# A change to a kernel

A Trainium2 kernel in raw Bass. Each change is traced through the code before it is run; then its result is given, and at the end why.

## The inputs

The reference program's inputs, by name, type and shape:

~~~text
x: float32 [32, 128, 128]
ctx_1024: float32 [32, 128, 128]
g_xattn: float32 [4]
g_ffn: float32 [4]
L0_xattn_Wq: float32 [128, 1024]
L0_xattn_bq: float32 [1024]
L0_xattn_Wk: float32 [128, 1024]
L0_xattn_bk: float32 [1024]
L0_xattn_Wv: float32 [128, 1024]
L0_xattn_bv: float32 [1024]
L0_xattn_Wo: float32 [1024, 128]
L0_xattn_bo: float32 [128]
L0_ffn_gate_w: float32 [8, 128]
L0_ffn_w1: float32 [8, 128, 128]
L0_ffn_b1: float32 [8, 128]
L0_ffn_w2: float32 [8, 128, 128]
L0_ffn_b2: float32 [8, 128]
L0_ffn_w3: float32 [8, 128, 128]
L0_ffn_b3: float32 [8, 128]
L0_ffn_sw1: float32 [256, 128]
L0_ffn_sw2: float32 [256, 128]
L0_ffn_sw3: float32 [128, 256]
L1_xattn_igate_kernel: float32 [384, 4]
L1_xattn_igate_bias: float32 [4]
L1_xattn_fgate_kernel: float32 [384, 4]
L1_xattn_fgate_bias: float32 [4]
L1_xattn_rms_scale: float32 [32]
L1_ffn_gate_w: float32 [8, 128]
L1_ffn_lb_bias: float32 [8]
L1_ffn_expert_gate_w: float32 [8, 64, 128]
L1_ffn_expert_up_w: float32 [8, 64, 128]
L1_ffn_expert_down_w: float32 [8, 128, 64]
L1_ffn_shared_gate_w: float32 [128, 128]
L1_ffn_shared_up_w: float32 [128, 128]
L1_ffn_shared_down_w: float32 [128, 128]
L2_xattn_ln_m_g: float32 [128]
L2_xattn_ln_m_b: float32 [128]
L2_xattn_ln_l_g: float32 [128]
L2_xattn_ln_l_b: float32 [128]
L2_xattn_Wq: float32 [128, 1024]
L2_xattn_Wkv: float32 [128, 2048]
L2_xattn_Wout: float32 [1024, 128]
L2_ffn_router_w: float32 [8, 128]
L2_ffn_router_b: float32 [8]
L2_ffn_fc1_w: float32 [8, 512, 128]
L2_ffn_fc1_b: float32 [8, 512]
L2_ffn_fc2_w: float32 [8, 128, 512]
L2_ffn_fc2_b: float32 [8, 128]
L2_ffn_layer_scale: float32 [8, 128]
L3_xattn_Wq: float32 [128, 128]
L3_xattn_Wk: float32 [128, 128]
L3_ffn_ln1_weight: float32 [128]
L3_ffn_ln1_bias: float32 [128]
L3_ffn_ln2_weight: float32 [128]
L3_ffn_ln2_bias: float32 [128]
L3_ffn_qkv_weight: float32 [192, 128]
L3_ffn_proj_weight: float32 [128, 128]
L3_ffn_router_weight: float32 [128, 8]
L3_ffn_moe_w1: float32 [8, 128, 256]
L3_ffn_moe_w2: float32 [8, 256, 128]
~~~

## The kernel

This version passes the check below. Parts that the changes do not touch are left out, as marked.

~~~python
from contextlib import ExitStack
import numpy as np
import concourse.bass as bass
from concourse import mybir
F32 = mybir.dt.float32
BF16 = mybir.dt.bfloat16
ALU = mybir.AluOpType
ACT = mybir.ActivationFunctionType
AX = mybir.AxisListType
ds = bass.ds
P = 128
NB = 32
D = 128
G4 = 4
NG = NB // G4
E = 8
BANK = 512
LN_EPS = 1e-5
class Chain:
    def __init__(self, eng, sem, base=0):
        self.eng, self.sem, self.base, self.n = eng, sem, base, 0
    def __call__(self, ins):
        ins.then_inc(self.sem, 1)
        self.n += 1
        self.eng.wait_ge(self.sem, self.base + self.n)
    def steps(self, n):
        assert self.n == n, (self.n, n)
def wait_apart(eng, sem):
    eng.sem_inc(sem, 1)
def per_row(ap, n):
    return ap.unsqueeze(2).to_broadcast([ap.shape[0], ap.shape[1], n])
def per_group(ap, n):
    return ap.unsqueeze(1).to_broadcast([ap.shape[0], n, ap.shape[1]])
# ... lines 34 to 36 left out
    def __init__(self, held):
        self.sems, self.held = [], held
class Space:
    def __init__(self, nc, ctx, name, k=None):
        self.nc, self.ctx, self.name = nc, ctx, name
        self.sem_ctx = ctx
        if k is not None:
            self.sem_ctx = k.finals.enter_context(ExitStack())
            k.stages.append(Stage(self.sem_ctx))
            self.stage = k.stages[-1]
    def sb(self, name, shape, dt=F32):
        return self.ctx.enter_context(self.nc.sbuf_tensor(f"{self.name}_{name}", shape, dt))
    def ps(self, name, shape, dt=F32):
        return self.ctx.enter_context(self.nc.psum_tensor(f"{self.name}_{name}_ps", shape, dt))
    def sem(self, name):
        sem = self.sem_ctx.enter_context(self.nc.semaphore(f"{self.name}_{name}"))
        if self.sem_ctx is not self.ctx:
            self.stage.sems.append(sem)
        return sem
# ... lines 56 to 60 left out
    last = k.stages[0].sems
    @block.sync
    def _(sp):
        for sem in last:
            sp.sem_clear(sem)
class Fetched:
    def __init__(self, s, k, name):
        k.fetches.append(self)
        self.arrived, self.loads, self.started = s.sem(f"{name}_weights"), [], False
# ... lines 70 to 74 left out
        for tile, src in self.loads:
            eng.dma_start(tile, src).then_inc(self.arrived, 16)
    def wait(self, eng):
        eng.wait_ge(self.arrived, 16 * len(self.loads))
class KeysAhead:
    def __init__(self, s, k, tiles, banks, slots):
        self.k, self.tiles, self.banks = k, tiles, banks
        self.kept = [s.sb(f"keys_kept{i}", [P, BANK]) for i in range(slots)]
        self.projected, self.taken = s.sem("keys_projected"), s.sem("keys_taken")
        self.stored = [s.sem(f"keys_stored{i}") for i in range(slots)]
# ... lines 85 to 110 left out
    def part(start, *shape, arena=arena):
        size = int(np.prod(shape))
        letters = "abc"[:len(shape)]
        flat = arena[:, start:start + size]
        if len(shape) == 1:
            return flat
        names = " ".join(letters)
        return flat.rearrange(f"p ({names}) -> p {names}", **dict(zip(letters, shape)))
# ... lines 119 to 125 left out
    f.w1, f.w2, f.w3 = (f.add(part(i * E * P, E, P, arena=arena2), d[f"L0_w{i + 1}T"]) for i in range(3))
    f.sw1, f.sw2, f.sw3 = (f.add(part((3 * E + 2 * i) * P, 2, P, arena=arena2), d[f"L0_sw{i + 1}T"]) for i in range(3))
    f.b1, f.b2, f.b3 = (f.add(s.sb(f"l0f_b{i}", [P, E])[:, :], d[f"L0_b{i}T"]) for i in (1, 2, 3))
# ... lines 129 to 139 left out
    f.w1, f.w2 = (f.add(part(E * D + i * E * 4 * P, E, 4, P), d[f"L2_w{i + 1}T"]) for i in range(2))
    f.scale_all = f.add(part(0, E, D), d["L2_ffn_layer_scale"].partition_broadcast(P))
    f.b1 = f.add(s.sb("l2f_b1", [P, E, 4])[:, :, :], d["L2_b1T"])
    f.scale8 = f.add(s.sb("l2f_scale8", [E, D])[:, :], d["L2_ffn_layer_scale"])
    f.bias8 = f.add(s.sb("l2f_bias8", [E, D])[:, :], d["L2_ffn_fc2_b"])
    f.router_bias = f.add(s.sb("l2f_router_bias", [P, E])[:, :], d["L2_ffn_router_b"].partition_broadcast(P))
# ... lines 146 to 153 left out
    f.w1, f.w2 = (f.add(part(E * D + i * E * 4 * P, E, 2, P), d[f"L3_w{i + 1}T"]) for i in range(2))
# ... lines 155 to 158 left out
    f.rows = f.add(part(0, NB, D), d["ctx"].rearrange("b p d -> p b d"))
def normalise(nc, k, name, source="x", twice=False, gain=None, shift=None, gate_w=None, logits=None, arriving=None,
              fetch=(), gains=None, attended=None):
    with ExitStack() as ctx:
        s = Space(nc, ctx, name, k)
        raw = {"x": k.x, "rows": k.rows}[source]
        stats = s.sb("stats", [P, NB, 6])
        mean, var, dif, rstd, rstd2, veps, veps2, shift_by = (s.sb(n, [P, NB]) for n in (
            "mean", "var", "dif", "rstd", "rstd2", "veps", "veps2", "shift_by"))
        halves = [slice(0, NB // 2), slice(NB // 2, NB)]
        powers = 2 if twice else 1
        scale = rstd2 if twice else rstd
# ... lines 171 to 175 left out
        BANKS = 4
        turned_ps = [s.ps(f"turned{i}", [P, BANK]) for i in range(BANKS)]
        logit_ps = [s.ps(f"logit{i}", [P, BANK]) for i in range(2)]
# ... lines 179 to 270 left out
                def route(g):
                    pe.wait_ge(evacuated, g + 1)
                    for t in range(g * G4, (g + 1) * G4):
                        at = t % (NB // 2)
                        ins = pe.matmul(logit_ps[t // (NB // 2)][:, at * E:(at + 1) * E], k.cols[:, t * P:(t + 1) * P],
                                        gate_w, start=True, stop=True)
                    ins.then_inc(logit_mm, 1)
# ... lines 278 to 346 left out
def normalise_measured(nc, k, name, twice=False, gain=None, shift=None, keep_rows=False, gate_w=None, columns=None,
# ... lines 348 to 350 left out
    with ExitStack() as ctx:
        s = Space(nc, ctx, name, k)
        mean, var, dif, scale, veps, shift_by = (s.sb(n, [P, NB]) for n in ("mean", "var", "dif", "scale", "veps", "shift_by"))
        parts = [slice(i, i + 2 * G4) for i in range(0, NB, 2 * G4)]
# ... lines 355 to 357 left out
        BANKS = 4
        WARM = 0 if gate_w is None else 24
        turned_ps = [s.ps(f"turned{i}", [P, BANK]) for i in range(BANKS)]
        logit_ps = [s.ps(f"logit{i}", [P, BANK]) for i in range(2)]
        warm_ps = s.ps("warm", [P, BANK])
        (chain, veps_ready, rstd_ready, scale_ready, normed, act_normed, turned, evacuated, logit_mm, logit_out) = (
            s.sem(n) for n in ("chain", "veps_ready", "rstd_ready", "scale_ready", "normed", "act_normed", "turned",
                               "evacuated", "logit_mm", "logit_out"))
# ... lines 366 to 418 left out
                def route(g):
                    pe.wait_ge(evacuated, g + 1)
                    for t in range(g * G4, (g + 1) * G4):
                        at = t % (NB // 2)
                        ins = pe.matmul(logit_ps[t // (NB // 2)][:, at * E:(at + 1) * E], columns[:, t * P:(t + 1) * P],
                                        gate_w, start=True, stop=True)
                    ins.then_inc(logit_mm, 1)
# ... lines 426 to 470 left out
def l0_attention(nc, k):
    H, DK = 16, 64
    C = H * DK // P
    SC = 1.0 / DK ** 0.5
    BODY, LAST_LAG = 2, 2
    LOOPS = (NB - 1 - LAST_LAG) // BODY
# ... lines 477 to 480 left out
        two = range(2)
# ... lines 482 to 490 left out
        score = [s.ps(f"score{i}", [P, BANK]) for i in range(4)]
# ... lines 492 to 502 left out
        def wait(eng, sem, q, per_tile, value):
            n = q * (BODY * per_tile) + value
            if not isinstance(q, int) or n >= 1:
                eng.wait_ge(sem, n)
        def schedule(eng, steps):
            def run(q, c):
                for step, behind in steps:
                    if not isinstance(q, int) or 0 <= q * BODY + c - behind < NB:
                        step(q, c - behind)
            for c in range(-1, LAST_LAG):
                run(0, c)
            with eng.Fori(0, LOOPS) as q:
                for c in range(LAST_LAG, LAST_LAG + BODY):
                    run(q, c)
            for c in range(LAST_LAG, NB + LAST_LAG - LOOPS * BODY):
                run(LOOPS, c)
        def tile(q, c):
            return (q * BODY + c) % NB
# ... lines 521 to 590 left out
                def exps(half):
                    def run(q, c):
                        for g in (2 * half, 2 * half + 1):
                            wait(act, nm_ready, q, 4, 4 * c + g + 1)
                            for h, chunk, i, p0 in heads(g):
                                act.activation(probs[c % 2][:, h, :], score[g][:, i * P:(i + 1) * P], ACT.Exp,
                                               bias=nm[:, h:h + 1], accum_out=sums[c % 2][:, h:h + 1]
                                               ).then_inc(probs_done, 1)
                    return run
                def take_output(half):
                    def run(q, c):
                        wait(act, av_mm, q, 2, 2 * c + half + 1)
                        act.activation(oT[:, 4 * half:4 * half + 4, :],
                                       av_ps[half][:, :].rearrange("p (c n) -> p c n", c=4), ACT.Copy).then_inc(o_ready, 1)
# ... lines 605 to 633 left out
                    def run(q, c):
                        for g in (2 * half, 2 * half + 1):
                            first = 8 * half + g % 2
                            wait(dve, s_mm, q, 4, 4 * c + g + 1)
                            dve.tensor_reduce(nm[:, first:first + 7:2], score[g][:, :].rearrange("p (h n) -> p h n", h=4),
                                              AX.X, ALU.max, negate=True).then_inc(nm_ready, 1)
                    return run
                def take_values(half):
                    def run(q, c):
                        wait(dve, v_mm, q, 2, 2 * c + half + 1)
                        dve.tensor_tensor(v[c % 2][:, 8 * half:8 * half + 8, :],
                                          proj[half][:, :].rearrange("p (h n) -> p h n", h=8),
                                          bv[:, half * BANK:(half + 1) * BANK].rearrange("p (h n) -> p h n", h=8),
                                          ALU.add).then_inc(v_out, 1)
# ... lines 648 to 672 left out
    for i, src in enumerate((p, rest)):
# ... lines 674 to 684 left out
        p, work, eq, mask = (s.sb(n, [P, NB, E]) for n in ("p", "work", "eq", "mask"))
        sel = [s.sb(f"sel{i}", [P, NB, E]) for i in range(2)]
        best = [s.sb(f"best{i}", [P, NB]) for i in range(2)]
        red = s.sb("red", [P, NB])
        turned_ps = [s.ps(f"turned{i}", [P, BANK]) for i in range(8)]
        rows = s.sb("rows", [E, NB * P])
        chain, shifted, exped, mask_ready, turned, taken = (s.sem(n) for n in (
            "chain", "shifted", "exped", "mask_ready", "turned", "taken"))
# ... lines 693 to 736 left out
        w1, w2, w3, sw1, sw2, sw3, b1, b2, b3 = w.w1, w.w2, w.w3, w.sw1, w.sw2, w.sw3, w.b1, w.b2, w.b3
        two = range(2)
# ... lines 739 to 923 left out
def l1_gates(nc, k):
    NH = 4
    with ExitStack() as ctx:
# ... lines 927 to 935 left out
        stats = s.sb("stats", [P, NB, 6])
        mean, dif, var, rstd = (s.sb(n, [P, NB]) for n in ("mean", "dif", "var", "rstd"))
        STAGES, HALF = 4, NB // 2
        normed = [s.sb(f"normed{i}", [P, G4, D]) for i in range(STAGES)]
        turned_ps = ps[2:6]
        (measured, moments, mean_ready, var_ready, rstd_ready, rows_ready, rows_turned, cols_ready) = (s.sem(n) for n in (
            "measured", "moments", "mean_ready", "var_ready", "rstd_ready", "rows_ready", "rows_turned", "cols_ready"))
        (joined, loaded, gate_mm, gate_out, spread, chain, sized, softened, ready, turned, copied) = (
            s.sem(n) for n in ("joined", "loaded", "gate_mm", "gate_out", "spread", "chain", "sized", "softened", "ready",
                               "turned", "copied"))
# ... lines 946 to 994 left out
                def take_cols(g):
                    act.wait_ge(rows_turned, g + 1)
                    act.activation(k.ctx_normed[:, g * G4:(g + 1) * G4, :],
                                   turned_ps[g % STAGES][:, :].rearrange("p (t s) -> p t s", t=G4), ACT.Identity,
                                   scale=norms[:, 0:1], bias=norms[:, 1:2]).then_inc(cols_ready, 1)
# ... lines 1000 to 1068 left out
def l1_attention(nc, k):
    NH, HD = 4, 32
    SC = HD ** -0.5
    PAIRS = NB // 2
    with ExitStack() as ctx:
        s = Space(nc, ctx, "l1a", k)
        two = range(2)
        v_all = s.sb("v_all", [P, NB, NH, HD + 1])
        RING = 4
# ... lines 1078 to 1121 left out
                def keep(job):
                    wait_kept(sp, job)
                    sp.dma_start(k.kv_ahead[job // 2, job % 2], kept[job % SLOTS][:, :]).then_inc(kept_out[job % SLOTS], 16)
# ... lines 1125 to 1309 left out
def l1_route(nc, k):
    with ExitStack() as ctx:
        s = Space(nc, ctx, "l1r", k)
        rows = s.sb("rows", [E, NB * P])
        p, rest, eq, mask = (s.sb(n, [P, NB, E]) for n in ("p", "rest", "eq", "mask"))
        sel = [s.sb(f"sel{i}", [P, NB, E]) for i in range(2)]
        best = [s.sb(f"best{i}", [P, NB]) for i in range(2)]
        red = s.sb("red", [P, NB])
        part = s.sb("part", [P, 2, E])
        total = s.sb("total", [P, 2, E])
        TURNS = 6
        turned_ps = [s.ps(f"turned{i}", [P, BANK]) for i in range(TURNS)]
        sum_ps = s.ps("sum", [P, BANK])
        chain, biased, squashed, mask_ready, part_ready, turned, summed, used, act_used = (s.sem(n) for n in (
            "chain", "biased", "squashed", "mask_ready", "part_ready", "turned", "summed", "used", "act_used"))
# ... lines 1325 to 1383 left out
def l1_mixture(nc, k):
    PAIRS, NC, RING = E // 2, E // 2 + 1, 4
    with ExitStack() as ctx:
# ... lines 1387 to 1389 left out
        two = range(2)
        hidden = [s.sb(f"hidden{i}", [P, NC, BANK]) for i in two]
        chosen = [s.sb(f"chosen{i}", [P, BANK]) for i in range(RING)]
        gate = [s.sb(f"gate{i}", [P, BANK]) for i in range(3)]
        g_ps, u_ps, y_ps, keys_ps = ([s.ps(f"{n}{i}", [P, BANK]) for i in two] for n in ("g", "u", "y", "keys"))
        keys = KeysAhead(s, k, range(NB), keys_ps, 4)
# ... lines 1396 to 1398 left out
        with nc.Block() as block:
# ... lines 1400 to 1479 left out
            def _(dve):
# ... lines 1481 to 1485 left out
                def add(g):
# ... lines 1487 to 1491 left out
                    for t in range(g * G4, (g + 1) * G4):
                        dve.bn_stats(k.stats[:, t, :], k.x[:, t, :]).then_inc(k.measured, 1)
                for g in range(NG):
                    for c in range(NC):
# ... lines 1496 to 1504 left out
                                          ).then_inc(multiplied, 1)
# ... lines 1506 to 1519 stand in the diff
        w = k.l2w_w
# ... lines 1521 to 1524 left out
        probs = [[s.sb(f"probs{i}{a}", [P, Q4, KV]) for a in two] for i in two]
# ... lines 1526 to 1536 stand in the diff
             "v_ready", "x_done", "nm_ready", "probs_done", "inv_ready", "scaled", "t_ready", "o_ready"))
        def wait(eng, sem, q, per_round, value, most=None):
            n = q * int(BODY * per_round) + value
            if isinstance(q, int) and most is not None:
# ... lines 1541 to 1558 stand in the diff
            return lambda q, c: step(q, c, a)
        def tile(q, c):
            return (q + c // 2) % NB
        def own_of(q, c):
            return k.cols[:, ds(tile(q, c) * P, P)]
        with nc.Block() as block:
# ... lines 1565 to 1578 left out
            def _(pool):
                def scale(q, c, a):
                    wait(pool, inv_ready, q, 2, 2 * c + a + 1)
                    p = probs[c % 2][a]
                    pool.tensor_tensor(p[:, :, :], p[:, :, :],
                                       per_row(inv[c % 2][a][:, :, :].rearrange("p i o -> p (i o)"), KV), ALU.mult
                                       ).then_inc(scaled, 1)
                def place_tile(q, c):
# ... lines 1587 to 1593 stand in the diff
                def scores(q, c):
                    wait(pe, q_ready, q, 1, c + 1)
                    wait(pe, k_ready, q, 2, 2 * (c + 1))
                    wait(pe, k_loaded[c % 2], q, 8, 16 * (c // 2 + 1))
                    for a in two:
                        wait(pe, probs_done, q, H8, H8 * (c - 1) + 4 * (a + 1))
                        for i in two:
                            for odd in two:
                                rows = slice(DK * odd, DK * odd + DK)
# ... lines 1603 to 1606 left out
                def apply(q, c):
                    wait(pe, p0_ready, q, 2, 2 * (c + 1))
                    wait(pe, p1_ready, q, 2, 2 * (c + 1))
                    wait(pe, v_ready, q, 2, 2 * (c + 1))
# ... lines 1611 to 1620 left out
                def keys(q, c, a):
                    if a == 0:
# ... lines 1623 to 1628 stand in the diff
                                        start=True, stop=True)
                    ins.then_inc(k_mm, 1)
                def queries(q, c):
                    wait(pe, p1_ready, q, 2, 2 * (c - 2))
                    for i in range(4):
                        chunk = 4 * (c % 2) + i
# ... lines 1635 to 1637 left out
                def turn_probs(q, c, a):
                    wait(pe, scaled, q, 2, 2 * c + a + 1)
                    for j in two:
# ... lines 1641 to 1648 left out
                        for h in range(Q4):
                            ins = pe.transpose(side[j][:, h * P:(h + 1) * P], probs[c % 2][a][:, h, j * P:(j + 1) * P],
                                               k.ident[:, :])
                        ins.then_inc(p_mm, 1)
                def values(q, c, a):
                    if a == 0:
                        if last(q, c):
                            wait(pe, v_ready, q, 2, 2 * c)
                        else:
                            wait(pe, k_ready, q, 2, 2 * (c + 3))
                        wait(pe, t_ready, q, TILE, c // 2 + 1)
                    else:
                        wait(pe, v_ready, q, 2, 2 * c + 1)
# ... lines 1662 to 1664 left out
                def output(q, c):
                    wait(pe, o_ready, q, 1, c + 1)
                    wait(pe, p0_ready, q, 2, 2 * (c + 2), most=2 * ROUNDS)
                    if isinstance(q, int) and q * BODY + c == ROUNDS - 1:
                        wait(pe, x_done, q, 1, c)
                    for i in range(4):
# ... lines 1671 to 1677 stand in the diff
            def _(act):
                def exps(a, odd):
                    def run(q, c):
                        wait(act, nm_ready, q, 4, 4 * c + 2 * a + odd + 1)
                        wait(act, p_mm, q, 4, 4 * (c - 2) + 2 * (a + 1))
                        for i in two:
                            act.activation(probs[c % 2][a][:, 2 * i + odd, :], s_ps[a][odd][:, i * KV:(i + 1) * KV], ACT.Exp,
                                           bias=nm[c % 2][a][:, i, odd:odd + 1],
                                           accum_out=sums[c % 2][a][:, i, odd:odd + 1]).then_inc(probs_done, 1)
                    return run
                def take_keys(q, c, a):
                    wait(act, k_mm, q, 2, 2 * c + a + 1)
                    wait(act, s_mm, q, 4, 4 * (c - 2) + 2 * (a + 1))
                    act.activation(kT[c % 2][:, 1, 2 * a:2 * a + 2, :], side[2 * a][:, 0:2 * P].rearrange("p (i s) -> p i s", i=2),
                                   ACT.Copy).then_inc(k_ready, 1)
                def take_p(q, c, a):
# ... lines 1694 to 1697 left out
                def take_output(q, c):
                    wait(act, av_mm, q, 1, c + 1)
# ... lines 1700 to 1707 stand in the diff
                    for a in two:
                        for odd in two:
                            wait(dve, s_mm, q, 4, 4 * c + 2 * a + odd + 1)
                            dve.tensor_reduce(nm[c % 2][a][:, :, odd:odd + 1].rearrange("p i o -> p (i o)"),
                                              s_ps[a][odd][:, :].rearrange("p (i s) -> p i s", i=2),
                                              AX.X, ALU.max, negate=True).then_inc(nm_ready, 1)
                def take_queries(q, c):
# ... lines 1715 to 1718 left out
                def take_p(q, c, a):
# ... lines 1720 to 1723 left out
                def take_values(q, c, a):
                    wait(dve, v_mm, q, 2, 2 * c + a + 1)
                    wait(dve, av_mm, q, 1, c - 1)
                    dve.tensor_copy(v[c % 2][:, 1, Q4 * a:Q4 * a + Q4, :].rearrange("p h d -> p (h d)"), side[2][:, 0:Q4 * DK]
                                    ).then_inc(v_ready, 1)
                def invert(q, c, a):
                    wait(dve, probs_done, q, H8, H8 * c + 4 * (a + 1))
                    dve.reciprocal(inv[c % 2][a][:, :, :], sums[c % 2][a][:, :, :]).then_inc(inv_ready, 1)
                def add_output(q, c):
                    wait(dve, y_mm, q, 1, c + 1)
                    wait(dve, x_done, q, 1, c)
                    xt = k.x[:, ds(tile(q, c), 1), :].rearrange("p o d -> p (o d)")
                    dve.scalar_tensor_tensor(out=xt, in0=side[0][:, 0:D], scalar=k.tg[:, 2:3], in1=xt,
# ... lines 1737 to 1748 stand in the diff
        w1, w2 = w.w1, w.w2
# ... lines 1750 to 1752 left out
        p, rest, eq = (s.sb(n, [P, NB, E]) for n in ("p", "rest", "eq"))
        sel = [s.sb(f"sel{i}", [P, NB, E]) for i in range(2)]
        best = [s.sb(f"best{i}", [P, NB]) for i in range(2)]
        red = s.sb("red", [P, NB])
        queued = s.sb("queued", [P, NB, E])
        carry, total, until, place = (s.sb(n, [P, E, NB]) for n in ("carry", "total", "until", "place"))
# ... lines 1759 to 1761 left out
        (chain, filled, shifted, exped, queue_ready, counted, h_mm, act_done, o_mm, added, stored) = (s.sem(n) for n in (
# ... lines 1763 to 1882 left out
def l3_attention(nc, k):
    H, DA, ROUNDS = 16, 8, 4
    Q4, NQ = 4, 4
    SC = DA ** -0.5
    BODY = 4
    LAST_LAG = 3
    AHEAD = 4
    FIRST = BODY
    LOOPS = (NB - AHEAD - FIRST) // BODY
    GT = 2
    NGT, WIDE, GROUP = NB // GT, GT * P, 1 / GT
    CHUNKS, EX = 4, E // GT
    PARTS = 2
    ADDS = EX
    LOWEST = -3e38
    with ExitStack() as ctx:
# ... lines 1899 to 1905 stand in the diff
        qT, kT = s.sb("qT", [P, P]), [s.sb(f"kT{i}", [P, Q4, P]) for i in two]
        score = [s.sb(f"score{i}", [P, H, P]) for i in range(4)]
        work = s.sb("work", [P, H, P])
# ... lines 1909 to 1922 left out
        stats = s.sb("stats", [P, GT, 6])
        dif, both, spread, mean, rstd, shift = (s.sb(n, [P, GT]) for n in (
            "dif", "both", "spread", "mean", "rstd", "shift"))
        normed = s.sb("normed", [P, GT, D])
        def spare(tile, start, *shape):
            flat = tile[:, :, :].rearrange("p h s -> p (h s)")[:, start:start + int(np.prod(shape))]
            names = "abc"[:len(shape)]
# ... lines 1930 to 1941 stand in the diff
        s_ps = [s.ps(f"s{i}", [P, BANK]) for i in two]
# ... lines 1943 to 1947 left out
        (filled, v_ready, q_mm, q_ready, s_mm, s_ready, found, nm_ready, probs_done, compared,
# ... lines 1949 to 1956 stand in the diff
             "bias_mm", "bias_ready", "base_step", "measured", "norm_step", "norm_done", "turned", "cols_ready"))
        FINDS = (2 * ROUNDS - 1) * H
        BASE_STEPS, NORM_STEPS = 3, 10
        def wait(eng, sem, q, per_element, value):
            n = q * int(BODY * per_element) + value
            if not isinstance(q, int) or n >= 1:
                eng.wait_ge(sem, n)
        def schedule(eng, steps, loops=LOOPS, first=-AHEAD):
            def run(q, c):
                for step, behind in steps:
                    if not isinstance(q, int) or 0 <= q * BODY + c - behind < NB:
                        step(q, c - behind)
# ... lines 1969 to 1976 left out
        def tile(q, c):
            return (q * BODY + c) % NB
# ... lines 1979 to 1990 left out
        with nc.Block() as block:
# ... lines 1992 to 2100 left out
            def _(pe):
# ... lines 2102 to 2151 left out
                def turn_weights(q, g):
                    wait(pe, w_staged, q, GROUP, g + 1)
                    wait(pe, cols_ready, q, GROUP, g - 1)
# ... lines 2155 to 2158 left out
                def bias_rows(q, g):
                    wait(pe, wT_ready, q, GROUP, g + 1)
                    wait(pe, cols_ready, q, GROUP, g)
# ... lines 2162 to 2165 left out
                def turn_rows(q, g):
# ... lines 2167 to 2170 left out
                    for j in range(GT):
                        ins = pe.transpose(misc_ps[:, j * P:(j + 1) * P], normed[:, j, :], k.ident[:, :])
# ... lines 2173 to 2180 stand in the diff
                output(0, 0, 1)
# ... lines 2182 to 2185 left out
                schedule(pe, [(for_part(output, 0), 1 - AHEAD), (for_part(hide, 0), -AHEAD), (for_part(hide, 1), -AHEAD),
# ... lines 2187 to 2193 left out
                              (for_part(apply, 2), 2), (for_part(turn_probs, 3), 2), (in_group(turn_weights, 0), -AHEAD),
                              (for_part(apply, 3), 2), (for_part(scores, 2), -1)], first=2 - AHEAD)
            @block.scalar
# ... lines 2197 to 2204 stand in the diff
                def take_p(q, c, n):
# ... lines 2206 to 2209 left out
                def take_y(q, u, x):
                    wait(act, o_mm, q, PARTS, PARTS * u + x + 1)
# ... lines 2212 to 2214 left out
                    for n in range(2 * GT):
                        e = expert(u, 2 * x + n // GT)
                        ins = act.activation(y[x][:, n, :], output_bank(u, x)[:, n * D:(n + 1) * D], ACT.Copy,
                                             scale=w_stage[u // GT % 2][:, n % GT, e:e + 1])
                    ins.then_inc(y_ready, 1)
                def exps(q, c, n):
                    if n == 0:
                        wait(act, nm_ready, q, 1, c + 1)
                        wait(act, p_mm, q, NQ, NQ * (c - 1))
                    for h in range(Q4 * n, Q4 * n + Q4):
                        ins = act.activation(probs[c % 2][:, h, :], score[c % 4][:, h, :], ACT.Exp,
                                             bias=nm[c % 2][:, h:h + 1]).then_inc(probs_done, 1)
# ... lines 2227 to 2281 left out
            def _(dve):
# ... lines 2283 to 2309 stand in the diff
                    return ps[:, :].rearrange("p (l e) -> p e l", e=E)
                link(dve.tensor_copy(total, by_expert(total_ps)))
# ... lines 2312 to 2316 left out
                for i in two:
                    kept = place[:, :, i * NB:(i + 1) * NB].rearrange("p e t -> p t e")
                    dve.tensor_tensor(sel[i], queued[:, i, :, :], kept, ALU.mult).then_inc(chain, 1)
                link.n += 2
                dve.wait_ge(chain, link.n)
                for i in two:
                    dve.tensor_tensor(sel[i], sel[i], per_row(best[i], E), ALU.mult).then_inc(chain, 1)
                link.n += 2
                dve.wait_ge(chain, link.n)
                link(dve.tensor_tensor(sel[0], sel[0], sel[1], ALU.add))
                dve.tensor_scalar(k.weight[:, :, :], sel[0], k.tg[:, 6:7], None, ALU.mult).then_inc(routed, 1)
# ... lines 2328 to 2363 left out
def l3_block_attention(nc, k):
    H, GK, R, HD, S, PJ = 16, 4, 4, 8, NB, 4
    SC = HD ** -0.5
    BODY = 4
# ... lines 2368 to 2371 left out
        two = range(2)
# ... lines 2373 to 2380 left out
        score = [s.sb(f"score{i}", [P, H, S]) for i in two]
# ... lines 2382 to 2400 left out
        def wait(eng, sem, q, per_n, value):
            n = q * (BODY * per_n) + value
            if not isinstance(q, int) or n >= 1:
                eng.wait_ge(sem, n)
        def schedule(eng, steps, between=None):
# ... lines 2406 to 2536 left out
                def exps(q, c):
                    wait(act, shifted, q, 1, c + 1)
                    act.activation(score[c % 2][:, :, :], score[c % 2][:, :, :], ACT.Exp).then_inc(exped, 1)
# ... lines 2540 to 2589 left out
def program(nc, d, out, first=0, last=99):
    with ExitStack() as ctx:
# ... lines 2592 to 2597 left out
        k.rows = s.sb("rows", [P, NB, D])
        k.cols = s.sb("cols", [P, NB * P])
        k.tg = s.sb("tg", [P, 8])
        k.ident, k.lower, k.upto, k.ones = (s.sb(n, [P, P]) for n in ("ident", "lower", "upto", "ones"))
        k.neg_half = s.sb("neg_half", [P, NB])
# ... lines 2603 to 2608 stand in the diff
        k.neg_top = nc.dram_tensor("neg_top", (P, P), F32, kind="Internal").ap()
        k.code_rows = nc.dram_tensor("code_rows", (E, NB * P), F32, kind="Internal").ap()
# ... lines 2611 to 2615 left out
        k.waited_pe, k.waited_pool, k.waited_dve = (s.sem(f"waited_{n}") for n in ("pe", "pool", "dve"))
        k.measured = s.sem("measured")
# ... lines 2618 to 2621 left out
        layers = [
            lambda: (normalise(nc, k, "n0a", arriving=k.x_in, fetch=(k.l0a_w, k.l0f_w, k.l1f_w, k.l1r_w, k.l2n_w, k.l3a_w, k.l3b_w)), l0_attention(nc, k)),
            lambda: (normalise_measured(nc, k, "n0f", fetch=(k.ctx_v_w,), keep_rows=True, gate_w=k.gates_w[:, 0, :], logits=k.logits),
                     l0_route(nc, k), l0_mixture(nc, k)),
            lambda: (normalise_measured(nc, k, "n1a", fetch=(k.ctx_cols_w, k.l2w_w)), l1_cross(nc, k)),
# ... lines 2627 to 2634 stand in the diff
            layer()
# ... lines 2636 to 2644 left out
def l3_block(nc, k):
    with ExitStack() as ctx:
# ... lines 2647 to 2651 left out
        normalise(nc, k, "n3m", attended=k.attended, gains=k.l3b_w, source="rows", gain=norms[:, 2:3], shift=norms[:, 3:4],
                  gate_w=k.gates_w[:, 3, :], logits=k.logits)
# ... lines 2654 to 2716 left out
~~~

## The check

Each version is built for the chip and then run in the instruction-level simulator with its race detector on. The run must end, and the outputs must be finite and agree with the reference within bounds. A version can fail by a data race, a semaphore race, a deadlock, NaN or inf, wrong values, a read of memory that it has not written, or a refusal by the build. The simulator fills memory that was never written with NaN and refuses most reads of bytes that still belong to an earlier tile.

## Change 1, to the kernel above

~~~diff
--- before.py
+++ after.py
@@ -1506,14 +1506,71 @@
                         if c == 2 and g:
                             add(g - 1)
                 add(NG - 1)
+class Chooser:
+    TILES, PARTS = 8, 5
+    def __init__(self, s, k):
+        self.k = k
+        self.p, self.rest, self.eq = (s.sb(f"choose_{n}", [P, self.TILES, E]) for n in ("p", "rest", "eq"))
+        self.red = s.sb("choose_red", [P, self.TILES])
+        self.chain, self.shifted, self.exped = (s.sem(f"choose_{n}") for n in ("chain", "shifted", "exped"))
+        self.linked = None
+        self.turns = 0
+    def exps(self, act, chunk):
+        act.wait_ge(self.shifted, self.turns_of(chunk))
+        act.activation(self.p[:, :, :], self.p[:, :, :], ACT.Exp).then_inc(self.exped, 1)
+    def turns_of(self, chunk):
+        self.first = chunk if self.first is None else self.first
+        return chunk - self.first + 1
+    first = None
+    def choose(self, dve, chunk, part):
+        k, p, rest, eq, red = self.k, self.p, self.rest, self.eq, self.red
+        if self.linked is None:
+            self.linked = Chain(dve, self.chain)
+        link = self.linked
+        tiles = slice(self.TILES * chunk, self.TILES * (chunk + 1))
+        logits = k.logits[:, tiles, :]
+        sel = [k.picked[:, i, tiles, :] for i in range(2)]
+        best = [k.best[:, i, tiles] for i in range(2)]
+        chosen = rest[:, :, 0:2].rearrange("p t i -> p i t")
+        def pick(i, src):
+            link(dve.tensor_reduce(best[i], src[:, :, :], AX.X, ALU.max))
+            link(dve.tensor_tensor(eq[:, :, :], src[:, :, :], per_row(best[i], E), ALU.is_equal))
+            link(dve.tensor_tensor(eq[:, :, :], eq[:, :, :], per_group(k.rank[:, :], self.TILES), ALU.mult))
+            link(dve.tensor_reduce(red[:, :], eq[:, :, :], AX.X, ALU.max))
+            link(dve.tensor_tensor(sel[i], eq[:, :, :], per_row(red[:, :], E), ALU.is_equal))
+        if part == 0:
+            link(dve.tensor_reduce(red[:, :], logits, AX.X, ALU.max))
+            dve.tensor_tensor(p[:, :, :], logits, per_row(red[:, :], E), ALU.subtract).then_inc(self.shifted, 1)
+        elif part == 1:
+            return
+        elif part == 2:
+            dve.wait_ge(self.exped, self.turns_of(chunk))
+            link(dve.tensor_reduce(red[:, :], p[:, :, :], AX.X, ALU.add))
+            link(dve.reciprocal(red[:, :], red[:, :]))
+            link(dve.tensor_tensor(p[:, :, :], p[:, :, :], per_row(red[:, :], E), ALU.mult))
+            pick(0, p)
+        elif part == 3:
+            link(dve.scalar_tensor_tensor(out=rest[:, :, :], in0=sel[0], scalar=-1e9, in1=p[:, :, :],
+                                          op0=ALU.mult, op1=ALU.add))
+            pick(1, rest)
+        else:
+            link(dve.scalar_tensor_tensor(out=red[:, :], in0=best[0], scalar=1e-9, in1=best[1], op0=ALU.add, op1=ALU.add))
+            link(dve.reciprocal(red[:, :], red[:, :]))
+            for i in range(2):
+                link(dve.tensor_tensor(best[i], best[i], red[:, :], ALU.mult))
+            for i in range(2):
+                link(dve.tensor_scalar(chosen[:, i, :], best[i], 1e-9, None, ALU.is_gt))
+            for i in range(2):
+                link(dve.tensor_tensor(sel[i], sel[i], per_row(chosen[:, i, :], E), ALU.mult))
 def l2_attention(nc, k):
     H, DK, KV = 16, 64, 2 * P
     H8, Q4 = 8, 4
     SC = DK ** -0.5
     ROUNDS = NB * H // H8
-    BODY, FIRST, LAST_LAG = 2, 4, 2
+    BODY, FIRST, LAST_LAG = 2, 6, 6
     LOOPS = (ROUNDS - 1 - FIRST) // BODY
     TILE = 1 / BODY
+    CHUNKS = NB // Chooser.TILES - 1
     two = range(2)
     with ExitStack() as ctx:
         s = Space(nc, ctx, "l2a", k)
@@ -1526,11 +1583,19 @@
         pT = [[s.sb(f"pT{a}{j}", [P, Q4, P]) for j in two] for a in two]
         oT = s.sb("oT", [P, 4, P])
         own_t = s.sb("own_t", [P, P])
+        moments, mean_var, veps, rstd = (s.sb(n, [P, w]) for n, w in (("moments", 6), ("mean_var", 2), ("veps", 1), ("rstd", 1)))
+        normed, normed_cols = s.sb("normed", [P, D]), s.sb("normed_cols", [P, P])
+        chooser = Chooser(s, k)
         k_loaded, v_loaded = ([s.sem(f"{n}_loaded{i}") for i in two] for n in "kv")
         nm, sums, inv = ([[s.sb(f"{n}{i}{a}", [P, 2, 2]) for a in two] for i in two] for n in ("nm", "sums", "inv"))
         s_ps = [[s.ps(f"s{a}{odd}", [P, BANK]) for odd in two] for a in two]
         av_ps = s.ps("av", [P, BANK])
         side = [s.ps(f"side{i}", [P, BANK]) for i in range(3)]
+        turned_ps, logit_ps = side[2][:, 0:P], side[2][:, 0:E]
+        (moments_made, measured, veps_ready, rstd_ready, row_ready, turned, cols_ready, logit_mm, logit_ready, row_kept,
+         cols_kept) = (s.sem(n) for n in (
+             "moments_made", "measured", "veps_ready", "rstd_ready", "row_ready", "turned", "cols_ready", "logit_mm",
+             "logit_ready", "row_kept", "cols_kept"))
         (k_mm, q_mm, p_mm, v_mm, y_mm, s_mm, av_mm, k_ready, q_ready, p0_ready, p1_ready, v_ready, x_done,
          nm_ready, probs_done, inv_ready, scaled, t_ready, o_ready) = (s.sem(n) for n in (
              "k_mm", "q_mm", "p_mm", "v_mm", "y_mm", "s_mm", "av_mm", "k_ready", "q_ready", "p0_ready", "p1_ready",
@@ -1541,18 +1606,31 @@
                 n = min(n, most)
             if not isinstance(q, int) or n >= 1:
                 eng.wait_ge(sem, n)
-        def schedule(eng, steps):
+        def schedule(eng, steps, beside=None, parts=0):
             def run(q, c):
                 for step, behind in steps:
                     if not isinstance(q, int) or 0 <= q * BODY + c - behind < ROUNDS:
                         step(q, c - behind)
+            def loop(first, last):
+                with eng.Fori(first, last) as q:
+                    for c in range(FIRST, FIRST + BODY):
+                        run(q, c)
             for c in range(-2, FIRST):
                 run(0, c)
-            with eng.Fori(0, LOOPS) as q:
-                for c in range(FIRST, FIRST + BODY):
-                    run(q, c)
-            for c in range(FIRST, ROUNDS + LAST_LAG - LOOPS * BODY):
-                run(LOOPS, c)
+            done = 0
+            for chunk in range(CHUNKS if beside else 0):
+                until = Chooser.TILES * (chunk + 1)
+                loop(done, until)
+                for part in range(parts):
+                    beside(chunk, part)
+                    for c in range(FIRST, FIRST + BODY):
+                        run(until + part, c)
+                done = until + parts
+            if done < LOOPS:
+                loop(done, LOOPS)
+            done = max(done, LOOPS)
+            for c in range(FIRST, ROUNDS + LAST_LAG - done * BODY):
+                run(done, c)
         def last(q, c):
             return isinstance(q, int) and q * BODY + c + 2 >= ROUNDS
         def part(step, a):
@@ -1587,7 +1665,25 @@
                     if c % 2 == 0:
                         wait(pool, v_mm, q, 2, 2 * c)
                         pool.tensor_copy(own_t[:, :], own_of(q, c)).then_inc(t_ready, 1)
-                schedule(pool, [(place_tile, 1), (part(scale, 0), 0), (part(scale, 1), 0)])
+                def inverse_std(q, c):
+                    if c % 2:
+                        t = c // 2
+                        wait(pool, measured, q, TILE, t + 1)
+                        wait(pool, row_ready, q, TILE, t)
+                        wait_apart(pool, k.waited_pool)
+                        pool.tensor_scalar(veps[:, :], mean_var[:, 1:2], LN_EPS, None, ALU.add).then_inc(veps_ready, 1)
+                        wait(pool, veps_ready, q, TILE, t + 1)
+                        pool.tensor_tensor(rstd[:, :], veps[:, :], k.neg_half[:, 0:1], ALU.pow).then_inc(rstd_ready, 1)
+                def keep(q, c):
+                    if c % 2:
+                        t = c // 2
+                        wait(pool, row_ready, q, TILE, t + 1)
+                        pool.tensor_copy(k.rows[:, ds(tile(q, c), 1), :].rearrange("p o d -> p (o d)"), normed[:, :]
+                                         ).then_inc(row_kept, 1)
+                        wait(pool, cols_ready, q, TILE, t + 1)
+                        pool.tensor_copy(own_of(q, c), normed_cols[:, :]).then_inc(cols_kept, 1)
+                schedule(pool, [(place_tile, 1), (part(scale, 0), 0), (part(scale, 1), 0), (inverse_std, 2), (keep, 6)])
+                pool.wait_ge(cols_kept, NB)
             @block.tensor
             def _(pe):
                 w.wait(pe)
@@ -1623,6 +1719,10 @@
                         wait(pe, x_done, q, 1, c - 3)
                     else:
                         wait(pe, v_ready, q, 2, 2 * (c - 2))
+                        if c % 2:
+                            wait(pe, cols_ready, q, TILE, (c - 7) // 2 + 1)
+                        else:
+                            wait(pe, logit_ready, q, TILE, (c - 8) // 2 + 1)
                     for i in two:
                         chunk = 4 * (c % 2) + 2 * a + i
                         ins = pe.matmul(side[2 * a][:, i * P:(i + 1) * P], wk[:, chunk * P:(chunk + 1) * P], own_of(q, c),
@@ -1671,7 +1771,20 @@
                         ins = pe.matmul(side[0][:, 0:D], oT[:, i, :], wo[:, 4 * (c % 2) + i, :], start=(i == 0),
                                         stop=(i == 3))
                     ins.then_inc(y_mm, 1)
-                schedule(pe, [(scores, 0), (apply, 2), (part(keys, 0), -1), (queries, -1), (part(keys, 1), -1),
+                def turn_row(q, c):
+                    if c % 2:
+                        t = c // 2
+                        wait(pe, row_ready, q, TILE, t + 1)
+                        wait(pe, v_ready, q, 2, 2 * (c + 4), most=2 * ROUNDS)
+                        wait(pe, logit_ready, q, TILE, t)
+                        pe.transpose(turned_ps, normed[:, :], k.ident[:, :]).then_inc(turned, 1)
+                def route(q, c):
+                    if c % 2:
+                        t = c // 2
+                        wait(pe, cols_ready, q, TILE, t + 1)
+                        wait(pe, v_ready, q, 2, 2 * (c + 5), most=2 * ROUNDS)
+                        pe.matmul(logit_ps, normed_cols[:, :], k.gates_w[:, 2, :], start=True, stop=True).then_inc(logit_mm, 1)
+                schedule(pe, [(scores, 0), (turn_row, 5), (route, 6), (apply, 2), (part(keys, 0), -1), (queries, -1), (part(keys, 1), -1),
                               (part(turn_probs, 0), 1), (part(values, 0), 1), (part(turn_probs, 1), 1),
                               (part(values, 1), 1), (output, 2)])
             @block.scalar
@@ -1700,8 +1813,19 @@
                     wait(act, y_mm, q, 1, c)
                     act.activation(oT[:, :, :], av_ps[:, :].rearrange("p (i s) -> p i s", i=4), ACT.Copy
                                    ).then_inc(o_ready, 1)
-                schedule(act, [(exps(0, 0), 0), (exps(0, 1), 0), (take_output, 2), (part(take_keys, 0), -1), (exps(1, 0), 0),
-                               (part(take_keys, 1), -1), (part(take_p, 0), 1), (exps(1, 1), 0), (part(take_p, 1), 1)])
+                def take_cols(q, c):
+                    if c % 2:
+                        t = c // 2
+                        wait(act, turned, q, TILE, t + 1)
+                        wait(act, logit_mm, q, TILE, t)
+                        wait(act, cols_kept, q, TILE, t)
+                        act.activation(normed_cols[:, :], turned_ps, ACT.Copy).then_inc(cols_ready, 1)
+                def choose(chunk, part):
+                    if part == 1:
+                        chooser.exps(act, chunk)
+                schedule(act, [(exps(0, 0), 0), (exps(0, 1), 0), (take_cols, 5), (take_output, 2), (part(take_keys, 0), -1),
+                               (exps(1, 0), 0), (part(take_keys, 1), -1), (part(take_p, 0), 1), (exps(1, 1), 0),
+                               (part(take_p, 1), 1)], choose, Chooser.PARTS)
             @block.vector
             def _(dve):
                 def maxima(q, c):
@@ -1737,12 +1861,39 @@
                                              op0=ALU.mult, op1=ALU.add).then_inc(x_done, 1)
                 def measure(q, c):
                     if c % 2:
+                        t = c // 2
                         wait(dve, x_done, q, 1, c + 1)
-                        dve.bn_stats(k.stats[:, ds(tile(q, c), 1), :].rearrange("p o s -> p (o s)"),
-                                     k.x[:, ds(tile(q, c), 1), :].rearrange("p o d -> p (o d)")).then_inc(k.measured, 1)
-                schedule(dve, [(maxima, 0), (take_queries, -1), (part(invert, 0), 0), (part(take_p, 0), 1),
+                        wait_apart(dve, k.waited_dve)
+                        dve.bn_stats(moments[:, :], k.x[:, ds(tile(q, c), 1), :].rearrange("p o d -> p (o d)")
+                                     ).then_inc(moments_made, 1)
+                        wait(dve, moments_made, q, TILE, t + 1)
+                        wait(dve, row_ready, q, TILE, t)
+                        wait_apart(dve, k.waited_dve)
+                        dve.bn_aggr(mean_var[:, :], moments[:, :]).then_inc(measured, 1)
+                def norm_row(q, c):
+                    if c % 2:
+                        t = c // 2
+                        wait(dve, rstd_ready, q, TILE, t + 1)
+                        wait(dve, turned, q, TILE, t)
+                        wait(dve, row_kept, q, TILE, t)
+                        dve.tensor_scalar(normed[:, :], k.x[:, ds(tile(q, c), 1), :].rearrange("p o d -> p (o d)"),
+                                          mean_var[:, 0:1], rstd[:, :], ALU.subtract, ALU.mult).then_inc(row_ready, 1)
+                def take_logits(q, c):
+                    if c % 2:
+                        wait(dve, logit_mm, q, TILE, c // 2 + 1)
+                        dve.tensor_tensor(k.logits[:, ds(tile(q, c), 1), :].rearrange("p o e -> p (o e)"), logit_ps,
+                                          router_bias, ALU.add).then_inc(logit_ready, 1)
+                def choose(chunk, part):
+                    if part == 0:
+                        dve.wait_ge(logit_ready, Chooser.TILES * (chunk + 1))
+                    chooser.choose(dve, chunk, part)
+                router_bias = k.l2f_w.router_bias
+                k.l2f_w.wait(dve)
+                schedule(dve, [(maxima, 0), (take_logits, 6), (take_queries, -1), (norm_row, 3), (part(invert, 0), 0), (part(take_p, 0), 1),
                                (part(take_values, 0), 1), (part(take_p, 1), 1), (part(take_values, 1), 1),
-                               (part(invert, 1), 0), (add_output, 2), (measure, 2)])
+                               (part(invert, 1), 0), (add_output, 2), (measure, 2)],
+                         choose, Chooser.PARTS)
+                dve.wait_ge(logit_ready, NB)
 def last_mixture(nc, k, name, gate, capacity, w):
     with ExitStack() as ctx:
         s = Space(nc, ctx, name, k)
@@ -1899,7 +2050,7 @@
         s = Space(nc, ctx, "l3a", k)
         w, wf = k.l3a_w, k.l2f_w
         wq = w.wq
-        w1, w2, b1, bias8, router_bias = wf.w1, wf.w2, wf.b1, wf.bias8, wf.router_bias
+        w1, w2, b1, bias8 = wf.w1, wf.w2, wf.b1, wf.bias8
         two = range(2)
         v_raw = [s.sb(f"v_raw{i}", [P, D]) for i in two]
         v = [s.sb(f"v{i}", [P, H, DA + 1]) for i in range(4)]
@@ -1930,12 +2081,11 @@
             return flat if len(shape) == 1 else flat.rearrange(f"p ({' '.join(names)}) -> p {' '.join(names)}",
                                                                **dict(zip(names, shape)))
         NE, LQ = NB * E, 2 * NB
-        p, rest, eq = (spare(score[3], i * NE, NB, E) for i in range(3))
         sel = [spare(score[3], (3 + i) * NE, NB, E) for i in two]
-        best = [spare(score[3], 5 * NE + i * NB, NB) for i in two]
-        red = spare(score[3], 5 * NE + 2 * NB, NB)
-        queued, carry, total, until = (spare(work, 2 * i * NE, *shape) for i, shape in enumerate((
-            (2, NB, E), (E, LQ), (E, LQ), (E, LQ))))
+        queued, best = k.picked, [k.best[:, i, :] for i in two]
+        carry, total, until = (spare(work, 2 * i * NE, E, LQ) for i in range(3))
+        chooser = Chooser(s, k)
+        LAST_CHUNK = NB // Chooser.TILES - 1
         place = spare(score[2], 0, E, LQ)
         capacity = int(1.2 * (NB * P // E + 1))
         ov_ps, p_ps, o2_ps, misc_ps = (s.ps(n, [P, BANK]) for n in ("o", "p", "l2o", "misc"))
@@ -1949,8 +2099,8 @@
          masked, p_mm, p_ready, av_mm, inv_ready, o_ready, x_done) = (s.sem(n) for n in (
              "filled", "v_ready", "q_mm", "q_ready", "s_mm", "s_ready", "found", "nm_ready",
              "probs_done", "compared", "masked", "p_mm", "p_ready", "av_mm", "inv_ready", "o_ready", "x_done"))
-        (chain, carry_made, shifted, exped, queue_ready, counted, routed) = (s.sem(n) for n in (
-            "chain", "carry_made", "shifted", "exped", "queue_ready", "counted", "routed"))
+        (chain, carry_made, queue_ready, counted, routed) = (s.sem(n) for n in (
+            "chain", "carry_made", "queue_ready", "counted", "routed"))
         (summed, h_mm, act_done, o_mm, y_ready, x_added, w_staged, wT_mm, wT_ready, bias_mm, bias_ready,
          base_step, measured, norm_step, norm_done, turned, cols_ready) = (s.sem(n) for n in (
              "summed", "h_mm", "act_done", "o_mm", "y_ready", "x_added", "w_staged", "wT_mm", "wT_ready",
@@ -2173,8 +2323,8 @@
                     ins.then_inc(turned, 1)
                 for at in range(2 * EX):
                     hide(0, 0, at)
-                pe.wait_ge(queue_ready, 2)
-                flat = queued.rearrange("p i t e -> p (i t e)")
+                pe.wait_ge(queue_ready, 1)
+                flat = queued[:, :, :, :].rearrange("p i t e -> p (i t e)")
                 pe.matmul(prefix_ps[:, :], k.upto[:, :], flat, start=True, stop=True).then_inc(counted, 1)
                 pe.matmul(total_ps[:, :], k.ones[:, :], flat, start=True, stop=True).then_inc(counted, 1)
                 output(0, 0, 0)
@@ -2197,8 +2347,7 @@
             def _(act):
                 w.wait(act)
                 wf.wait(act)
-                act.wait_ge(shifted, 1)
-                act.activation(p, p, ACT.Exp).then_inc(exped, 1)
+                chooser.exps(act, LAST_CHUNK)
                 def take_cols(q, g):
                     wait(act, turned, q, GROUP, g + 1)
                     act.activation(k.cols[:, ds(first_tile(q, g) * P, WIDE)], misc_ps[:, 0:WIDE], ACT.Copy).then_inc(cols_ready, 1)
@@ -2283,27 +2432,9 @@
                 w.wait(dve)
                 wf.wait(dve)
                 link = Chain(dve, chain)
-                link(dve.tensor_tensor(k.logits[:, :, :], k.logits[:, :, :], per_group(router_bias, NB), ALU.add))
-                link(dve.tensor_reduce(red, k.logits[:, :, :], AX.X, ALU.max))
-                dve.tensor_tensor(p, k.logits[:, :, :], per_row(red, E), ALU.subtract).then_inc(shifted, 1)
-                dve.wait_ge(exped, 1)
-                link(dve.tensor_reduce(red, p, AX.X, ALU.add))
-                link(dve.reciprocal(red, red))
-                link(dve.tensor_tensor(p, p, per_row(red, E), ALU.mult))
-                top_two(link, dve, k, p, rest, eq, red, best, sel)
-                link(dve.scalar_tensor_tensor(out=red, in0=best[0], scalar=1e-9, in1=best[1], op0=ALU.add, op1=ALU.add))
-                link(dve.reciprocal(red, red))
-                chosen = rest[:, :, 0:2].rearrange("p t i -> p i t")
-                for i in two:
-                    dve.tensor_tensor(best[i], best[i], red, ALU.mult).then_inc(chain, 1)
-                link.n += 2
-                dve.wait_ge(chain, link.n)
-                for i in two:
-                    dve.tensor_scalar(chosen[:, i, :], best[i], 1e-9, None, ALU.is_gt).then_inc(chain, 1)
-                link.n += 2
-                dve.wait_ge(chain, link.n)
-                for i in two:
-                    dve.tensor_tensor(queued[:, i, :, :], sel[i], per_row(chosen[:, i, :], E), ALU.mult).then_inc(queue_ready, 1)
+                for part in range(Chooser.PARTS):
+                    chooser.choose(dve, LAST_CHUNK, part)
+                dve.sem_inc(queue_ready, 1)
                 dve.wait_ge(counted, 2)
                 dve.wait_ge(carry_made, 2)
                 def by_expert(ps):
@@ -2603,6 +2734,7 @@
         k.rank = s.sb("rank", [P, E])
         k.gates_w = s.sb("gates_w", [P, 4, E])
         k.logits, k.weight = (s.sb(n, [P, NB, E]) for n in ("logits", "weight"))
+        k.picked, k.best = s.sb("picked", [P, 2, NB, E]), s.sb("best", [P, 2, NB])
         k.stats = k.logits[:, :, 0:6]
         k.aT, k.emT = s.sb("aT", [P, P]), s.sb("emT", [P, P])
         k.expert_weight = s.sb("expert_weight", [P, E])
@@ -2627,8 +2759,7 @@
             lambda: (normalise_measured(nc, k, "n1f", fetch=(k.l2f_w,), gate_w=k.gates_w[:, 1, :], logits=k.logits),
                      l1_route(nc, k), l1_mixture(nc, k)),
             lambda: l2_cross(nc, k),
-            lambda: (normalise_measured(nc, k, "n2f", keep_rows=True, gate_w=k.gates_w[:, 2, :], logits=k.logits),
-                     l3_attention(nc, k)),
+            lambda: l3_attention(nc, k),
             lambda: l3_block(nc, k),
         ]
         for layer in layers[first:last]:
~~~

### Trace

1. Hunks in diff order.
   - `Chooser`: SBUF `choose_p/rest/eq/red`, semaphores `choose_chain/shifted/exped`; works on `k.logits`, `k.picked` and `k.best`, 8 tiles at a time.
   - `l2_attention` constants: `FIRST, LAST_LAG = 6, 6`, `CHUNKS = 3`.
   - New tiles `moments`, `mean_var`, `veps`, `rstd`, `normed`, `normed_cols`. `turned_ps` and `logit_ps` both lie in `side[2]`. Eleven new semaphores.
   - `schedule`: loops split for engines with `beside`.
   - Pool: `inverse_std` (lag 2), `keep` (lag 6).
   - PE: extra waits in `keys` for a=1, and new `turn_row` (lag 5) and `route` (lag 6).
   - ACT: `take_cols` (lag 5) and the chooser's Exp.
   - DVE: `measure` rewritten; `norm_row` (3), `take_logits` (6) and the chooser.
   - `l3_attention`: routing of chunks 0 to 2 removed, queue in `k.picked`, `queue_ready` counts to 1.
   - `program`: `k.picked` and `k.best` added, the `n2f` normalisation removed.

2. Loop counts. `ROUNDS = 64` and `LOOPS = (64-1-6)//2 = 28`. PE runs rounds -2 to 5, then q=0..27 with c=6,7 (rounds 6 to 61), then q=28 with c=6..13 (rounds 62 to 69). DVE and ACT: `loop(0,8)` ends at round 21, parts at q=8..12, `loop(13,16)`, parts 16..20, `loop(21,24)`, parts 24..28 (rounds 54 to 63). Then `done = 29` and c=6..11 gives rounds 64 to 69. All engines cover the same rounds.

3. Can the chooser deadlock? Before chunk 0, DVE has finished round 21, whose `take_logits` handles cc=15, t=7, so `logit_ready` can reach 8. The wait is 8. ACT's Exp stands one round pair after DVE's part 0, and DVE waits for `exped` at part 2. ACT at q=9 needs `shifted` 1, issued at q=8 on DVE. No cycle appears.

4. Chooser data. `red` feeds the subtract after a `link` wait. `p` goes to ACT through `shifted` and back through `exped`. Each following step goes through `link`. `k.best` and `k.picked` slices are written before they are read. Chunk 3 is done in `l3_attention`, then `dve.sem_inc(queue_ready, 1)` follows a completed `link` wait, so the PE read of `queued` is ordered even though the increment is a sequencer one.

5. The row chain. `bn_stats` then `bn_aggr` has the wait on `moments_made`; `mean_var` is overwritten only after `row_ready >= t`. `veps` and `rstd` also wait for `row_ready >= t`. `normed` waits for `turned >= t` and `row_kept >= t`. `normed_cols` waits for `logit_mm >= t` and `cols_kept >= t`. These single buffers are closed by those waits. `moments` for t is overwritten after `norm_row(t-1)` waited for `rstd_ready`, which follows `bn_aggr(t-1)`.

6. `k.stats` aliases `k.logits`. Old `measure` wrote it; the new one writes `moments`, and the removed `n2f` was the reader after this layer. `router_bias` was requested by the `n1f` fetch and `k.l2f_w.wait(dve)` precedes its use. Pool touches only SBUF operands; DVE's `take_logits` has one PSUM input. Both are legal.

7. PSUM `side[2]`. PE order in round R: `scores(R)`, `turn_row(R-5)`, `route(R-6)`, `apply(R-2)`, `keys0(R+1)`, `queries(R+1)`, `keys1(R+1)`, `turn_probs0(R-1)`, `values0(R-1)`, `turn_probs1`, `values1`, `output(R-2)`. `side[2]` is written by `turn_row` (even R), `route` (odd R), `keys1` and the `values`.
   Before `turn_row`: `v_ready >= 2*(c+4) = 2(R-1)`, both value halves of round R-1 taken. Before `route`: `2*(c+5) = 2(R-1)`, the same. Both are right.

8. Middle trip, R=20: `turn_row(15)`, t=7. `keys1(21)` has c odd and waits `cols_ready >= (21-7)//2+1 = 8`, which is ACT's read of t=7. R=21: `route(15)`, t=7; `keys1(22)` waits `logit_ready >= (22-8)//2+1 = 8`. Both reads are covered. `values0(R-1)` then waits `k_ready >= 2*(c+3)`, after `keys1`. First trips: R=6, `turn_row(1)`, t=0, `keys1(7)` waits `cols_ready >= 1`. Right.

9. Last trips: what covers the read when there are no more keys? `keys` runs for rounds up to 63, hence PE round 62 at the latest. Round 62: `turn_row(57)`, t=28, covered by `keys1(63)`, which waits `cols_ready >= 29`.
   Round 63: `route(57)`, t=28, writes `logit_ps = side[2][:, 0:E]`. `keys1(64)` does not exist, so its `logit_ready >= 29` is never waited for here. `values0(62)` follows: `last` gives 62+2 >= 64, true, so it waits `v_ready >= 2*62 = 124` and `t_ready >= 32`. The value product goes to the `side[2]` that `take_values` reads as `side[2][:, 0:Q4 * DK]`, overlapping columns 0 to 7.

10. Does some other edge order `take_logits(57)` before `values0(62)`? DVE round 63 is `maxima(63)`, `take_logits(57)`, then `invert(63,0)`, `take_p(62,0)`, `take_values(62,0)`. `v_ready` 124 comes from `take_values(61,1)`, DVE round 62. `scaled` 125 comes from `invert(62,0)`, round 62. `apply(61)` waits for p and v of round 61, taken in round 62. `t_ready` 32 comes from Pool's `place_tile(62)`, which stands before `keep(57)`, and Pool never waits on `logit_ready`. PE's next wait for `logit_ready >= 29` is `turn_row(59)` in round 64. No printed edge orders the DVE read before this PE write.

11. The same in round 64: `turn_row(59)`, t=29, transposes into `side[2][:, 0:P]`. ACT's `take_cols(59)` reads it. `values0(63)` waits `v_ready >= 126` and `t_ready >= 32` only; `cols_ready >= 30` is first waited for by `route(59)` in round 65. `scaled` 127 descends from `probs_done` of round 63, before `take_cols(59)` on ACT. So PE may overwrite the bank while ACT reads it. The Trainium skill's page on PSUM says two engines at once in one bank and quadrant collide, and the hardware does not arbitrate.

12. Left-out lines: part of `turn_probs` (1641 to 1648) and the matmul of `values` (1662 to 1664) are unseen and untouched by the diff. The semaphores `cols_ready` and `logit_ready` are new in this function, so those lines cannot wait on them. The visible work of `turn_probs` is in `side[j]`, j in 0 and 1, whose previous users finish in DVE and ACT round 62 (for `values0(62)`) or 63.

13. Remaining places. `keep` overwrites `k.cols` of a tile whose keys and queries ended rounds earlier, ordered through `cols_ready`. Final waits `cols_kept >= 32` and `logit_ready >= 32` match 32 odd rounds. Space totals cannot be formed; growth is small.

14. Weighing: everything in the steady state closes, but the drain misses two waits that `keys1` supplied before. Steps 9 and 11 give unordered accesses to `side[2]` between PE and DVE and between PE and ACT. Real timing may give right numbers, yet the race detector should report it. The forecast is a data race in the last rounds of `l2_attention`.

Verdict before the run: it fails with a data race (chance of passing: 12 in 100).

### Result

The version deadlocked.

~~~text
DeadlockException: Deadlock detected!
simulate(): machine quiescent with 18 timeline(s) still parked — deadlock:
  Core 0: PL waits for DVE, DVE waits for PL.
  The program has branches, so an instruction said to be still to come may never run.
  Core 0: PL is stuck at I-8619 (TensorTensor, kernel.py:1661): l2a_inv_ready (Sem226) is 12 and must be >= 13. DVE I-11361 (Reciprocal, kernel.py:1855) would add 1, but comes 3 instructions after I-26507, where DVE is stuck; 71 more instructions would add to it.
  Core 0: DVE is stuck at I-26507 (FusedRegOps, just before kernel.py:1879): l2a_row_kept (Sem184) is 0 and must be >= 1. PL I-8655 (TensorCopy, kernel.py:1681) would add 1, but comes 16 instructions after I-8619, where PL is stuck; 4 more instructions would add to it.
  Core 0: PE is stuck at I-9211 (
~~~

## Trying a fix

Pool is stuck in `scale(6, 0)`: `inv_ready` is 12, needs 13. DVE would add it in `invert(6, 0)`, but stands earlier in round 6 at `norm_row(3)`, t=1, whose `row_kept` wait needs 1. Only `keep(1)` adds that; at lag 6 Pool runs it in round 7, after `scale(6, 0)`. The added pair `norm_row` at 3, `keep` at 6 closes the cycle. PE's part of the message is cut. The row copy must come by Pool round 5; the column copy need not, and `take_cols` has lag 5. So `keep` is split: rows at lag 4, columns at 6. `cols_kept` already closes one round early. Separately, steps 9 and 11 found drain reads of `side[2]` unordered before `values`; its `last` branch gets both waits.

~~~diff
--- before.py
+++ after.py
@@ -1675,5 +1675,5 @@
                         wait(pool, veps_ready, q, TILE, t + 1)
                         pool.tensor_tensor(rstd[:, :], veps[:, :], k.neg_half[:, 0:1], ALU.pow).then_inc(rstd_ready, 1)
-                def keep(q, c):
+                def keep_row(q, c):
                     if c % 2:
                         t = c // 2
@@ -1681,7 +1681,11 @@
                         pool.tensor_copy(k.rows[:, ds(tile(q, c), 1), :].rearrange("p o d -> p (o d)"), normed[:, :]
                                          ).then_inc(row_kept, 1)
+                def keep_cols(q, c):
+                    if c % 2:
+                        t = c // 2
                         wait(pool, cols_ready, q, TILE, t + 1)
                         pool.tensor_copy(own_of(q, c), normed_cols[:, :]).then_inc(cols_kept, 1)
-                schedule(pool, [(place_tile, 1), (part(scale, 0), 0), (part(scale, 1), 0), (inverse_std, 2), (keep, 6)])
+                schedule(pool, [(place_tile, 1), (part(scale, 0), 0), (part(scale, 1), 0), (inverse_std, 2), (keep_row, 4),
+                                (keep_cols, 6)])
                 pool.wait_ge(cols_kept, NB)
             @block.tensor
@@ -1755,4 +1759,6 @@
                         if last(q, c):
                             wait(pe, v_ready, q, 2, 2 * c)
+                            wait(pe, logit_ready, q, TILE, (c - 4) // 2)
+                            wait(pe, cols_ready, q, TILE, (c - 3) // 2)
                         else:
                             wait(pe, k_ready, q, 2, 2 * (c + 3))
~~~

`norm_row(c)` in DVE round c+3 now needs `keep_row(c-2)` from Pool round c+2, which needs only DVE rounds up to c+2, so the cycle is gone. The drain waits ask `logit_ready` 29 and `cols_ready` 29 in round 63, then 29 and 30 in round 64; their producers stand at the front of those rounds. No tile or semaphore is added. The risk lies in left-out lines, the `k.measured` counts and the routing moved to `Chooser`; the stopped run did not reach that routing. Chance of passing: 71 in 100.

The patched version passed the check.

The run confirms that the deadlock is gone; the patched version was not run on a chip. It cures the fault: the splitting only moves the row copy two rounds earlier, and every part of the change stays. The drain waits had no run of their own, and the case for them is traced with lines 1641 to 1648 and 1662 to 1664 left out; two of the four repeat waits PE has already made. "must come by Pool round 5" is too strict: round 6 ahead of `scale(6, 0)` would do. `cols_ready` 29 comes from ACT round 62.

## Why change 1 failed

The rule comes from the code and the message: a wait in an engine's program blocks everything behind it, and here each of two waits needs an increment behind the other. Before the change no printed DVE step of `l2_attention` waited directly for a Pool semaphore. For the drain, a PSUM write must be ordered after the last read; `keys` had supplied that order. A chip would hang too; the Trainium skill's page on debugging hangs names unsatisfiable semaphore waits as a cause.

The trace in hindsight. Step 5 is right that the wait for `row_kept >= t` orders the reuse of `normed`, but it did not ask whether that wait could be met. Step 3 wrote "No cycle appears" after tracing only the chooser. Placing `(keep, 6)` and `(norm_row, 3)` in rounds, with `scale` ahead of `keep` and `invert` behind `norm_row`, would have shown the block. Step 14's "everything in the steady state closes" is false for the same reason: the block comes in round 6, the first round of the loop. Step 7 names the wrong round: `v_ready >= 2(R-1)` says that the value halves up to round R-2 are taken. Those of round R-1 are written later in PE round R, so its conclusion that the waits suffice stands.

Steps 9 to 11 named a second fault, the unprotected `side[2]` reads in the drain. The failing run stopped long before, so no run showed it. The patched version supplies the two missing edges in `values`: `logit_ready` 29 at round 63 and `cols_ready` 30 at round 64. Step 14 ranked this late race first because the early cycle was missed.

To carry over. When waits across engines are added to a lagged schedule, turn each one into the producer's round and position, and check that the producer does not stand behind a wait that needs, directly or through other engines, something the waiting engine issues later.
